# A change to a kernel

A Trainium2 kernel in raw Bass. Each change is traced through the code before it is run; then its result is given, and at the end why.

## The kernel

This version passes the check below. Parts that the changes do not touch are left out, as marked.

~~~python
from contextlib import ExitStack
import concourse.bass as bass
from concourse import mybir
ALU = mybir.AluOpType
ACT = mybir.ActivationFunctionType
AX = mybir.AxisListType
F32 = mybir.dt.float32
BF16 = mybir.dt.bfloat16
FP16 = mybir.dt.float16
F32R = mybir.dt.float32r
I32 = mybir.dt.int32
P = 128
EPS = 1e-5
def ceil_div(a, b):
    return -(-a // b)
def gnn_moe(nc, x, src, dst, W1T, b1, W2T, b2, Wd1T, bd1, Wd2T, bd2, Wd3T, bd3, gate_w, gate_i,
            w1, w2, out):
    N, D = x.shape
    E = src.shape[0]
    HID, LAT = W1T.shape[1], W2T.shape[1]
    DEC1, DEC2 = Wd1T.shape[1], Wd2T.shape[1]
    T, TOPK = gate_w.shape
    NE, _, FF = w1.shape
    KD, KF = D // P, FF // P
    CH = ceil_div(N, P)
    TAIL = N - (CH - 1) * P
    NP = CH * P
    TC = T // P
    GROUP = 2
    WINDOW = 12
    COLS = CH * WINDOW
    BATCH = 8
    BG = BATCH // GROUP
    ROWT = 4
    ROWG = ROWT // GROUP
    ROWS = ceil_div(E, ROWT * P)
    TILES = ROWS * ROWT
    GROUPS = TILES // GROUP
    NBATCH = ceil_div(TILES, BATCH)
    WIDE = 44
    WIDE_LAST = 2 * WINDOW
    SLOTS = 160
    MORE = SLOTS - P
    J = TC * TOPK
    RING = 4
    BUILD_BANKS = 4
    NWIN = ceil_div(N, WINDOW)
    FULL = E // (ROWT * P)
    LEFT = E - FULL * ROWT * P
    NO_SOURCE = 8191
    FULL_BATCHES = NBATCH - 1
    LAST_GROUPS = GROUPS - FULL_BATCHES * BG
    assert CH * WIDE <= 512 and T % P == 0 and ROWS <= P and N - 1 + WINDOW <= NP and NWIN * WINDOW <= NP
    assert RING == BUILD_BANKS and LEFT > 0 and ROWS == FULL + 1
    FEATURES = 3
    HEAD = 24
    assert (NBATCH - 1 - HEAD) % BUILD_BANKS == 0 and HEAD % BUILD_BANKS == 0 and HEAD > 2 * CH + FEATURES - 1
    SPANS = [(a, min(512, NP - a)) for a in range(0, NP, 512)]
    CHUNKS = [(a // P, (a + n) // P) for a, n in SPANS]
    assert len(SPANS) == 3 and SPANS[0][1] == T
    ctx = ExitStack()
    with ctx:
        def sb(name, shape, dt=F32):
            return ctx.enter_context(nc.sbuf_tensor(name, shape, dt))
        def sb2(name, shape, dt, second):
            with nc.sbuf_tensor(name, shape, dt) as first:
                pass
            size = first.bytes() // P // 4
            return first, sb(second, [P, size], F32R)
        def sem(name):
            return ctx.enter_context(nc.semaphore(name))
        bank = [ctx.enter_context(nc.psum_tensor(f"bank{i}", [P, 512], F32)) for i in range(8)]
        x_sb = sb("x_sb", [P, CH, D])
# ... lines 74 to 85 left out
        ew1, ew1_r = sb2("ew1", [P, NE, KD, FF], F32, "ew1_r")
        ew2, ew2_r = sb2("ew2", [P, NE, KF, D], F32, "ew2_r")
        at, at_r = sb2("at", [P, CH, NP], BF16, "at_r")
        at2, at2_r = sb2("at2", [P, CH, NP], BF16, "at2_r")
        at_flat = at[:, :, :].rearrange("p c n -> p (c n)").bitcast(F32)
        at2_flat = at2[:, :, :].rearrange("p c n -> p (c n)").bitcast(F32)
# ... lines 92 to 96 left out
        W_HI = 3
        w1_len, w2_len = KD * FF, KF * D
        w_hi = at_r[:, 0:W_HI * (w1_len + w2_len)].rearrange("p (b n) -> p b n", b=W_HI)
        hidden = at2_r[:, 0:4 * KF * T].rearrange("p (b h k t) -> p b h k t", b=2, h=2, k=KF)
        w1_lo = ew1_r[:, :].rearrange("p (e k n) -> p e k n", e=NE, k=KD)
        w2_lo = ew2_r[:, :].rearrange("p (e k n) -> p e k n", e=NE, k=KF)
        ring, ring_r = sb2("ring", [P, RING * BATCH * (P + COLS)], BF16, "ring_r")
# ... lines 104 to 111 left out
        H_RAW = 3
# ... lines 113 to 115 left out
        TP = NBATCH * BATCH
# ... lines 117 to 121 left out
        DIFFS = 6
# ... lines 123 to 125 left out
        SHARED = [b for b in range(1, NBATCH) if b % 6 != 0]
# ... lines 127 to 144 left out
        xn = sb("xn", [P, 2, D])
        SWEPT = 4
        sweep = xn[:, :, :].rearrange("p a n -> p (a n)").bitcast(BF16).rearrange("p (i n) -> p i n", i=SWEPT)
        XG = 3
        xg = ring_flat[:, 0:XG * 2 * D].rearrange("p (b h n) -> p b h n", b=XG, h=2)
        hs_raw = ring_flat[:, XG * 2 * D:XG * 2 * D + 2 * KF * SLOTS // 2].rearrange("p (k t) -> p k t", k=KF)
        hs = at2_r[:, 3 * NP:3 * NP + 4 * KF * SLOTS].rearrange("p (b h k t) -> p b h k t", b=2, h=2, k=KF)
        y_out = at2_flat[:, 0:4 * D].rearrange("p (b h n) -> p b h n", b=2, h=2)
        y_got = at_flat[:, 0:J * D].rearrange("p (j n) -> p j n", j=J)
        rank_hot = ring[:, 5 * NP:5 * NP + J * SLOTS].bitcast(FP16).rearrange("p (j n) -> p j n", j=J)
# ... lines 155 to 157 left out
        before = sb("before", [P, P], BF16)
        token_no = sb("token_no", [P, TC])
        ident = sb("ident", [P, P])
# ... lines 161 to 170 left out
        rstd = sb("rstd", [P, 2, CH])
# ... lines 172 to 187 left out
        x2_rows = nc.dram_tensor("x2_rows", [T, D], F32).ap()
        y_rows = nc.dram_tensor("y_rows", [NE * SLOTS, D], F32).ap()
# ... lines 190 to 196 left out
        s_ew = sem("s_ew")
# ... lines 198 to 257 left out
        s_rstd2 = sem("s_rstd2")
        s_xn2 = sem("s_xn2")
        s_xn2T = sem("s_xn2T")
# ... lines 261 to 271 left out
        s_x2_stored = [sem(f"s_x2_stored{i}") for i in range(2)]
# ... lines 273 to 276 left out
        s_whi_act = sem("s_whi_act")
# ... lines 278 to 281 left out
        s_down_sp = sem("s_down_sp")
# ... lines 283 to 297 left out
        NCONST = 14
        PAD_ROW = (ROWS - 1) // 32 * 32
        NWG = 11
        HALF = ceil_div(CH, 2)
        HALVES = [(0, HALF), (HALF, CH)]
        H2_BANK = [3, 7, 3]
        D1_BANK = [3, 2, 3]
        def is_slow(eng):
            eng.wait_ge(s_slow, 1)
            _, (v,) = nc.values_load_multi_w_load_instructions(
                slow_i[0:1, 0:1], engines=[eng.engine], min_val=0, max_val=1,
                skip_runtime_bounds_check_because="the flag is clamped to 0 and 1 when it is made")
            return v
        def is_path(eng, which):
            eng.wait_ge(s_path, 2)
            _, (v,) = nc.values_load_multi_w_load_instructions(
                path_i[0:1, which:which + 1], engines=[eng.engine], min_val=0, max_val=1,
                skip_runtime_bounds_check_because="the flag is 0 or 1")
            return v
        def weights(e):
            return [ew1[:, e].rearrange("p k n -> p (k n)"), ew2[:, e].rearrange("p k n -> p (k n)")]
        def weights_lo(e):
            return [ew1_r[:, e * w1_len:(e + 1) * w1_len], ew2_r[:, e * w2_len:(e + 1) * w2_len]]
        def weights_hi(e):
            return [w_hi[:, e % W_HI, 0:w1_len], w_hi[:, e % W_HI, w1_len:]]
        def load_edges(eng, k, a):
            eng.dma_start(edges[0:FULL, k, :],
                          a[0:FULL * rowlen].rearrange("(r e) -> r e", e=rowlen)).then_inc(s_edges, 16)
            eng.dma_start(edges[FULL:ROWS, k, 0:LEFT],
                          a[FULL * rowlen:E].rearrange("(a e) -> a e", a=1)).then_inc(s_edges, 16)
        @block.sync
        def _(sp):
            sp.wait_ge(s_edge_pad, 2)
            load_edges(sp, 0, src)
            for c in range(CH):
                n = P if c < CH - 1 else TAIL
                if n < P:
                    sp.wait_ge(s_xpad, 1)
                sp.dma_start(x_sb[0:n, c, :], x[c * P:c * P + n, :]).then_inc(s_x[c], 16)
            sp.dma_start(w1t_sb[:, :, :], W1T.rearrange("(k p) n -> p k n", p=P)).then_inc(s_wg, 16)
            sp.dma_start(w2t_sb[:, :], W2T).then_inc(s_wg, 16)
# ... lines 339 to 350 left out
            for e in range(NE):
                sp.dma_start(ew1[:, e], w1[e].rearrange("(k p) n -> p k n", p=P)).then_inc(s_ew, 16)
                sp.dma_start(ew2[:, e], w2[e].rearrange("(k p) n -> p k n", p=P)).then_inc(s_ew, 16)
            def store_rest():
                for c in range(TC, CH):
                    n = P if c < CH - 1 else TAIL
                    sp.wait_ge(s_x2, c + 1)
                    sp.dma_start(out[c * P:c * P + n, :], x_sb[0:n, c, :]).then_inc(s_out_rest, 16)
            dense = is_path(sp, 0)
            with sp.If(dense != 0):
                store_rest()
                for c in range(TC):
                    sp.wait_ge(s_acc, TC * (NE - 1) + c + 1)
                    sp.dma_start(out[c * P:(c + 1) * P, :], x_sb[:, c, :]).then_inc(s_out, 16)
                sp.wait_ge(s_out_rest, 16 * (CH - TC))
                sp.wait_ge(s_out, 16 * TC)
            sparse = is_path(sp, 1)
            with sp.If(sparse != 0):
                for c in range(TC):
                    sp.wait_ge(s_xn2, c + 1)
                    sp.dma_start(x2_rows[c * P:(c + 1) * P, :], xn[:, c % 2]).then_inc(s_x2_stored[c % 2], 16)
                store_rest()
                for e in range(NE):
                    r = e * SLOTS
                    sp.wait_ge(s_y, e + 1)
                    sp.dma_start(y_rows[r:r + P, :], y_out[:, e % 2, 0]).then_inc(s_y_stored[e % 2], 16)
                    sp.wait_ge(s_y_more, e + 1)
                    sp.dma_start(y_rows[r + P:r + SLOTS, :], y_out[0:MORE, e % 2, 1]).then_inc(s_y_stored[e % 2], 16)
                for c in range(TC):
                    sp.wait_ge(s_done, c + 1)
                    sp.dma_start(out[c * P:(c + 1) * P, :], x_sb[:, c, :]).then_inc(s_out, 16)
                sp.wait_ge(s_out_rest, 16 * (CH - TC))
                sp.wait_ge(s_out, 16 * TC)
        @block.gpsimd
        def _(pool):
            nc.gpsimd.memset(ident[:, :], 0.0).then_inc(s_const, 1)
            nc.gpsimd.memset(ident_bf[:, :], 0.0).then_inc(s_const, 1)
            pool.wait_ge(s_const, 2)
            for m in (ident, ident_bf):
                nc.gpsimd.affine_select(out=m[:, :], in_=m[:, :], compare_op=ALU.not_equal, fill=1.0, base=0,
# ... lines 391 to 400 left out
            nc.gpsimd.memset(chosen[:, J], 0.0).then_inc(s_const, 1)
            pool.wait_ge(s_const, 11)
            nc.gpsimd.affine_select(out=before[:, :], in_=ones_bf[:, :], compare_op=ALU.is_gt, fill=0.0, base=0,
                                    pattern=[[1, P]], channel_multiplier=-1).then_inc(s_const, 1)
            nc.gpsimd.memset(b2_sb[:, :], 0.0).then_inc(s_const, 1)
            nc.gpsimd.memset(zeros_bf[:, :], 0.0).then_inc(s_const, 1)
            nc.gpsimd.memset(x_sb[:, CH - 1, :], 0.0).then_inc(s_xpad, 1)
            nc.gpsimd.memset(at_flat, 0.0).then_inc(s_at_zero, 1)
            pool.wait_ge(s_lo, 1)
            for i, b in enumerate(SHARED):
                if i >= DIFFS:
                    pool.wait_ge(s_ready, SHARED[i - DIFFS] + 1)
                nc.gpsimd.tensor_tensor(diff[:, i % DIFFS], iota_lanes[:, :].unsqueeze(1).to_broadcast([P, BATCH, P]),
                                        src_lo[:, b * BATCH:(b + 1) * BATCH].unsqueeze(2).to_broadcast([P, BATCH, P]),
                                        ALU.subtract).then_inc(s_diff, 1)
            pool.wait_ge(s_agg1, len(SPANS))
            nc.gpsimd.memset(part3[:, :, LAT:], 0.0).then_inc(s_q2_pad, 1)
            pool.wait_ge(s_ew, 16 * 2 * NE)
            pool.wait_ge(s_agg2, len(SPANS))
            for e in range(2):
                for w, hi in zip(weights(e), weights_hi(e)):
                    nc.gpsimd.tensor_copy(hi, w).then_inc(s_whi, 1)
            dense = is_path(pool, 0)
            with pool.If(dense != 0):
                for e in range(2, NE):
                    if e >= W_HI:
                        pool.wait_ge(s_down, TC * (e - W_HI + 1))
                    for w, hi in zip(weights(e), weights_hi(e)):
                        nc.gpsimd.tensor_copy(hi, w).then_inc(s_whi, 1)
            sparse = is_path(pool, 1)
            with pool.If(sparse != 0):
                def gather(e):
                    if e >= XG:
                        pool.wait_ge(s_xgT, 2 * (e - XG + 1))
                    nc.gpsimd.indirect_dma_start(xg[:, e % XG, 0], None, x2_rows,
                                                 bass.IndirectOffsetOnAxis(rows_i[:, e:e + 1].bitcast(mybir.dt.uint32), 0)
                                                 ).then_inc(s_gathered[e % XG], 16)
                    nc.gpsimd.indirect_dma_start(xg[0:MORE, e % XG, 1], None, x2_rows,
                                                 bass.IndirectOffsetOnAxis(more_i[:, e:e + 1].bitcast(mybir.dt.uint32), 0)
                                                 ).then_inc(s_gathered[e % XG], 16)
                pool.wait_ge(s_rows_i, 2)
                for i in range(2):
                    pool.wait_ge(s_x2_stored[i], 16 * TC // 2)
                for e in range(XG):
                    gather(e)
# ... lines 446 to 448 left out
                for i in range(2):
                    pool.wait_ge(s_y_stored[i], 32 * NE // 2)
                for j in range(J):
                    nc.gpsimd.indirect_dma_start(y_got[:, j], None, y_rows,
# ... lines 453 to 455 left out
        def _(dve):
            chain = [0]
            def link(ins):
                chain[0] += 1
                ins.then_inc(s_dve, 1)
                dve.wait_ge(s_dve, chain[0])
# ... lines 462 to 479 left out
            def by_tile(bank_, width=TILES):
                return bank_[:, 0:width].rearrange("p (t r) -> p r t", t=ROWT)
# ... lines 482 to 504 left out
            def one_hots(slot, lo, hi, lanes, i_diff=None):
                n = BATCH
                if i_diff is None:
                    v.tensor_tensor(hot_src[:, slot], iota_lanes[:, :].unsqueeze(1).to_broadcast([P, n, P]),
                                    lo.unsqueeze(2).to_broadcast([P, n, P]), ALU.is_equal)
                else:
                    dve.wait_ge(s_diff, i_diff + 1)
                    v.tensor_scalar(hot_src[:, slot], diff[:, i_diff % DIFFS], 0.0, None, ALU.is_equal)
                return v.tensor_tensor(hot_dst[:, slot], lanes.unsqueeze(1).to_broadcast([P, n, COLS]),
                                       hi.unsqueeze(2).to_broadcast([P, n, COLS]), ALU.is_equal)
# ... lines 515 to 567 left out
                    def again(ins):
                        turn[0] += 1
                        ins.then_inc(s_gen_dve, 1)
                        dve.wait_ge(s_gen_dve, w * steps + turn[0])
# ... lines 572 to 614 left out
            def route(ins):
                routed[0] += 1
                ins.then_inc(s_route, 1)
                dve.wait_ge(s_route, routed[0])
# ... lines 619 to 637 left out
            def scale_sum1(i):
                a, n = SPANS[i]
                dve.wait_ge(s_dinv_row, i + 1)
                dve.wait_ge(s_agg1, i + 1)
                v.tensor_tensor(h1t[:, a:a + n], bank[4 + i][:, 0:n], dinv_row[:, a:a + n], ALU.mult).then_inc(s_agg1s, 1)
            def scale_h2(i):
                a, b = CHUNKS[i]
                dve.wait_ge(s_h2, i + 1)
                v.tensor_tensor(g2[:, a:b], bank[H2_BANK[i]][:, 0:(b - a) * LAT].rearrange("p (c n) -> p c n", n=LAT),
                                dinv_col[:, a:b].unsqueeze(2).to_broadcast([P, b - a, LAT]), ALU.mult).then_inc(s_g2, 1)
            def rest_h2(i):
                a, b = CHUNKS[i]
                dve.wait_ge(s_g2, i + 1)
                dve.wait_ge(s_q0, i + 1)
                v.tensor_tensor(rest2[:, a:b], g2[:, a:b], part2[:, a:b, 0:LAT], ALU.subtract).then_inc(s_q0r, 1)
            def third_h2(i):
                a, b = CHUNKS[i]
                dve.wait_ge(s_q0r, i + 1)
                dve.wait_ge(s_q1, i + 1)
                v.tensor_tensor(part3[:, a:b, 0:LAT], rest2[:, a:b], part2[:, a:b, LAT:2 * LAT], ALU.subtract).then_inc(s_q2, 1)
# ... lines 658 to 669 left out
            dve.wait_ge(s_rows_sum, 1)
            v.tensor_copy(rows_i[:, :], bank[0][:, 0:NE]).then_inc(s_rows_i, 1)
            v.tensor_copy(more_i[:, :], bank[0][0:MORE, NE:2 * NE]).then_inc(s_rows_i, 1)
            for i, (a, n) in enumerate(SPANS):
                dve.wait_ge(s_agg2, i + 1)
                v.tensor_tensor(zt[:, a:a + n], bank[4 + i][:, 0:n], dinv_row[:, a:a + n], ALU.mult).then_inc(s_agg2s, 1)
            def weights_rest(e):
                dve.wait_ge(s_whi, 2 * (e + 1))
                second_parts(e)
            def second_parts(e):
                for w, hi, lo in zip(weights(e), weights_hi(e), weights_lo(e)):
                    v.tensor_tensor(lo, w, hi.bitcast(F32), ALU.subtract).then_inc(s_wlo, 1)
            def hidden_rest(i):
                e, k = divmod(i, KF)
                dve.wait_ge(s_hhi, i + 1)
                v.tensor_tensor(hidden[:, e % 2, 1, k], h_raw[:, i % H_RAW], hidden[:, e % 2, 0, k].bitcast(F32),
                                ALU.subtract).then_inc(s_hlo, 1)
            def tokens_rest(c):
                dve.wait_ge(s_xn2t, c + 1)
                v.tensor_tensor(xn2t_lo[:, :, c * P:(c + 1) * P], bank[2 + c % 2][:, :].rearrange("p (k n) -> p k n", k=KD),
                                xn2t[:, :, c * P:(c + 1) * P].bitcast(F32), ALU.subtract).then_inc(s_xn2l, 1)
            for c in range(CH):
                dve.wait_ge(s_d3, c + 1)
                v.tensor_tensor(x_sb[:, c], x_sb[:, c], bank[4 + c % 4][:, 0:D], ALU.add).then_inc(s_x2, 1)
                if c < TC:
                    dve.wait_ge(s_x2, c + 1)
                    link(v.bn_stats(stats[:, c], x_sb[:, c]))
                    ins = v.bn_aggr(mv[:, c], stats[:, c])
                    if c == TC - 1:
# ... lines 699 to 702 left out
                        v.scalar_tensor_tensor(rstd[:, 1, 0:TC], mv[:, 0:TC, 0], -1.0, rstd[:, 0, 0:TC],
                                               ALU.mult, ALU.mult).then_inc(s_rstd2, 1)
                if c == TC + 1:
                    weights_rest(0)
            weights_rest(1)
            dense = is_path(dve, 0)
            with dve.If(dense != 0):
                for c in range(TC):
                    tokens_rest(c)
# ... lines 712 to 722 left out
                                               ALU.mult, ALU.add).then_inc(s_acc, 1)
                        if e + 1 < NE and c < KF:
                            hidden_rest(KF * (e + 1) + c)
            sparse = is_path(dve, 1)
            with dve.If(sparse != 0):
                def gathered_rest(e):
                    for i in range(2):
                        dve.wait_ge(s_xg_hi, 2 * e + i + 1)
                        v.tensor_tensor(xg_t[:, e % 2, 1, 2 * i:2 * i + 2],
                                        bank[i][:, 0:2 * SLOTS].rearrange("p (k t) -> p k t", k=2),
                                        xg_t[:, e % 2, 0, 2 * i:2 * i + 2].bitcast(F32), ALU.subtract).then_inc(s_xg_lo, 1)
                gathered_rest(0)
                gathered_rest(1)
                for e in range(NE):
                    dve.wait_ge(s_hs_hi, e + 1)
                    v.tensor_tensor(hs[:, e % 2, 1], hs_raw, hs[:, e % 2, 0].bitcast(F32), ALU.subtract).then_inc(s_hs_lo, 1)
                    if e + 2 < NE:
                        dve.wait_ge(s_whi_act, 2 * (e + 1))
                        second_parts(e + 2)
                        gathered_rest(e + 2)
                    dve.wait_ge(s_down_sp, 2 * e + 1)
                    if e >= 2:
                        dve.wait_ge(s_y_stored[e % 2], 32 * (e // 2))
# ... lines 746 to 754 left out
        def _(act):
            act.wait_ge(s_edge_pad, 2)
            load_edges(act, 1, dst)
            def swept(i):
                if i >= SWEPT:
                    act.wait_ge(s_sum if i - SWEPT < CH else s_square, (i - SWEPT) % CH + 1)
                return sweep[:, i % SWEPT]
            act.wait_ge(s_const, NCONST)
            nc.scalar.activation(table_use[:, :], one[:, :], ACT.Sqrt)
            for c in range(CH):
                act.wait_ge(s_x[c], 16)
                nc.scalar.activation(swept(c), x_sb[:, c], ACT.Identity, accum_out=sums[:, 0, c:c + 1]).then_inc(s_sum, 1)
            act.wait_ge(s_mean, 1)
            for c in range(CH):
                nc.scalar.activation(swept(CH + c), x_sb[:, c], ACT.Square, bias=neg_mean[:, c:c + 1],
                                     accum_out=sums[:, 1, c:c + 1]).then_inc(s_square, 1)
            def normalise(c):
                if c >= 2:
                    act.wait_ge(s_xnT, c - 1)
                nc.scalar.activation(xn[:, c % 2], x_sb[:, c], ACT.Identity, scale=rstd[:, 0, c:c + 1],
                                     bias=rstd[:, 1, c:c + 1]).then_inc(s_xn, 1)
            def keep_transposed(c):
                act.wait_ge(s_xnT, c + 1)
                nc.scalar.copy(xnt[:, :, c * P:(c + 1) * P],
                               bank[4 + c % 2][:, :].rearrange("p (k n) -> p k n", k=KD)).then_inc(s_xnt, 1)
            def keep_h(c):
                act.wait_ge(s_h, c + 1)
                nc.scalar.copy(h_sb[:, c], bank[6 + c % 2][:, 0:HID]).then_inc(s_hsb, 1)
            def columns(b, n, wide=WIDE):
                return nc.values_load_multi_w_load_instructions(
                    column_i[0:1, bass.ds(b, n)], engines=[act.engine], min_val=0, max_val=NP - wide,
                    skip_runtime_bounds_check_because="columns are kept in the matrix when they are made")[1]
            def place(b, j, column, wide=WIDE):
                act.wait_ge(s_summed, b + 1)
                if not (isinstance(b, int) and b == 0):
                    act.wait_ge(s_placed, b)
                nc.scalar.copy(at[:, :, bass.ds(column, wide)],
                               bank[j][:, 0:CH * wide].rearrange("p (c n) -> p c n", c=CH)).then_inc(s_placed, 1)
# ... lines 793 to 825 left out
            for c in range(CH):
                nc.scalar.activation(part[:, 0, c], h_sb[:, c], ACT.Copy, scale=dinv_col[:, c:c + 1]).then_inc(s_p0, 1)
            for i, (a, b) in enumerate(HALVES):
                act.wait_ge(s_r0, i + 1)
# ... lines 830 to 833 left out
            def finish_h1(i):
                a, n = SPANS[i]
                act.wait_ge(s_agg1s, i + 1)
                nc.scalar.activation(h1t[:, a:a + n], h1t[:, a:a + n], ACT.Relu, bias=b1_sb[:, :]).then_inc(s_h1t, 1)
            def first_h2(i):
                a, b = CHUNKS[i]
                act.wait_ge(s_g2, i + 1)
                nc.scalar.copy(part2[:, a:b, 0:LAT], h_sb[:, a:b, 0:LAT]).then_inc(s_q0, 1)
            def second_h2(i):
                a, b = CHUNKS[i]
                act.wait_ge(s_q0r, i + 1)
                nc.scalar.copy(part2[:, a:b, LAT:2 * LAT], rest2[:, a:b]).then_inc(s_q1, 1)
# ... lines 846 to 854 left out
            def finish_z(i):
                a, n = SPANS[i]
                act.wait_ge(s_agg2s, i + 1)
                nc.scalar.activation(zt[:, a:a + n], zt[:, a:a + n], ACT.Identity, bias=b2_sb[:, :]).then_inc(s_zt, 1)
            def finish_y1(i):
                a, n = SPANS[i]
                act.wait_ge(s_d1, i + 1)
                nc.scalar.activation(y1t[:, a:a + n], bank[D1_BANK[i]][:, 0:n], ACT.Relu, bias=bd1_sb[:, :]).then_inc(s_y1, 1)
            def finish_y2(i):
                a, n = SPANS[i]
                for k in range(2):
                    act.wait_ge(s_d2, 2 * i + k + 1)
                    nc.scalar.activation(y2t[:, k, a:a + n], bank[k][:, 0:n], ACT.Relu, bias=bd2_sb[:, k:k + 1]).then_inc(s_y2, 1)
            def normalise_tokens(c):
                nc.scalar.activation(xn[:, c % 2], x_sb[:, c], ACT.Identity, scale=rstd[:, 0, c:c + 1],
                                     bias=rstd[:, 1, c:c + 1]).then_inc(s_xn2, 1)
            def keep_tokens(c):
                act.wait_ge(s_xn2T, c + 1)
                nc.scalar.copy(xn2t[:, :, c * P:(c + 1) * P],
                               bank[2 + c % 2][:, :].rearrange("p (k n) -> p k n", k=KD)).then_inc(s_xn2t, 1)
            finish_z(0)
            finish_y1(0)
            finish_z(1)
            finish_y1(1)
            finish_y2(0)
            finish_z(2)
            finish_y1(2)
            finish_y2(1)
            finish_y2(2)
            act.wait_ge(s_mv2, 1)
            nc.scalar.activation(rstd[:, 1, 0:TC], mv[:, 0:TC, 1], ACT.Sqrt, bias=eps[:, :]).then_inc(s_std2, 1)
            dense = is_path(act, 0)
            with act.If(dense != 0):
                act.wait_ge(s_rstd2, 1)
                normalise_tokens(0)
                normalise_tokens(1)
                for c in range(TC):
                    keep_tokens(c)
                    if c + 2 < TC:
                        act.wait_ge(s_xn2T, c + 1)
                        normalise_tokens(c + 2)
                for e in range(NE):
                    for k in range(KF):
                        i = KF * e + k
# ... lines 899 to 903 left out
                        if e >= 2:
                            act.wait_ge(s_down, TC * (e - 1))
                        nc.scalar.copy(hidden[:, e % 2, 0, k], h_raw[:, i % H_RAW]).then_inc(s_hhi, 1)
            sparse = is_path(act, 1)
            with act.If(sparse != 0):
                def keep_gathered(e):
                    if e >= 2:
                        act.wait_ge(s_up_sp, e - 1)
                    for i in range(2):
                        act.wait_ge(s_xgT, 2 * e + i + 1)
                        nc.scalar.copy(xg_t[:, e % 2, 0, 2 * i:2 * i + 2],
                                       bank[i][:, 0:2 * SLOTS].rearrange("p (k t) -> p k t", k=2)).then_inc(s_xg_hi, 1)
                def first_parts(e):
                    if e >= W_HI:
                        act.wait_ge(s_down_sp, 2 * (e - W_HI + 1))
                    for w, hi in zip(weights(e), weights_hi(e)):
                        nc.scalar.copy(hi, w).then_inc(s_whi_act, 1)
                act.wait_ge(s_rstd2, 1)
                for c in range(TC):
                    if c >= 2:
                        act.wait_ge(s_x2_stored[c % 2], 16 * (c // 2))
                    normalise_tokens(c)
                first_parts(2)
                keep_gathered(0)
                keep_gathered(1)
                for e in range(NE):
# ... lines 930 to 935 left out
                    if e >= 2:
                        act.wait_ge(s_down_sp, 2 * (e - 1))
                    nc.scalar.copy(hs[:, e % 2, 0], hs_raw).then_inc(s_hs_hi, 1)
                    if e >= 1 and e + 2 < NE:
                        first_parts(e + 2)
                    if e + 2 < NE:
                        keep_gathered(e + 2)
                    act.wait_ge(s_down_sp, 2 * e + 2)
                    if e >= 2:
                        act.wait_ge(s_y_stored[e % 2], 32 * (e // 2))
                    nc.scalar.copy(y_out[0:MORE, e % 2, 1], bank[5 + 2 * (e % 2)][0:MORE, 0:D]).then_inc(s_y_more, 1)
        @block.tensor
        def _(pe):
# ... lines 949 to 960 left out
            def transpose_features(c):
                pe.wait_ge(s_xn, c + 1)
                if c >= 2:
                    pe.wait_ge(s_xnt, c - 1)
                for k in range(KD):
                    last = nc.tensor.transpose(bank[4 + c % 2][:, k * P:(k + 1) * P], xn[:, c % 2, k * P:(k + 1) * P], ident[:, :])
                last.then_inc(s_xnT, 1)
            def project(c):
                if c == 0:
                    pe.wait_ge(s_wg, 16 * NWG)
                pe.wait_ge(s_xnt, c + 1)
                if c >= 2:
                    pe.wait_ge(s_hsb, c - 1)
                for k in range(KD):
                    last = mm(bank[6 + c % 2][:, 0:HID], xnt[:, k, c * P:(c + 1) * P], w1t_sb[:, k],
                              start=(k == 0), stop=(k == KD - 1))
                last.then_inc(s_h, 1)
# ... lines 978 to 1030 left out
            def degrees(counts):
                for c in range(CH):
                    for s in range(CH):
                        mm(bank[3][:, c:c + 1], counts[:, s, c * P:(c + 1) * P], ones_bf[:, 0:1],
                           start=False, stop=False)
# ... lines 1036 to 1046 left out
            def neighbours(parts, wait_part, done, after_span, before_last=None):
                def add(counts, k, s, spans):
                    for i in spans:
                        a, n = SPANS[i]
                        mm(bank[4 + i][:, 0:n], parts[k][:, s], counts[:, s, a:a + n],
                           start=(counts is at and k == 0 and s == 0), stop=False)
                def add_own(k, c, stop=False):
                    i = c * P // 512
                    return mm(bank[4 + i][:, c * P - SPANS[i][0]:(c + 1) * P - SPANS[i][0]], parts[k][:, c], ident_bf[:, :],
                              start=False, stop=stop)
                last_k = len(parts) - 1
                for k in range(last_k):
                    for s in range(CH):
                        wait_part(k, s)
                        add(at, k, s, range(len(SPANS)))
                        if k or s:
                            add_own(k, s)
                    if k == 0:
                        add_own(k, 0)
                        with pe.If(slow != 0):
                            for kk in range(len(parts)):
                                for s in range(CH):
                                    wait_part(kk, s)
                                    add(at2, kk, s, range(len(SPANS)))
                if before_last:
                    before_last()
                for i, (a, b) in enumerate(CHUNKS):
                    for s in range(CH):
                        wait_part(last_k, s)
                        add(at, last_k, s, [i])
                    for c in range(a, b):
                        last = add_own(last_k, c, stop=(c == b - 1))
                    last.then_inc(done, 1)
                    after_span(i)
            def wait_part1(k, s):
                if k == 0:
                    pe.wait_ge(s_p0, s + 1)
                else:
                    pe.wait_ge(s_p1 if k == 1 else s_p2, 1 if s < HALF else 2)
            def product_h2(i):
                a, b = CHUNKS[i]
                pe.wait_ge(s_h1t, i + 1)
                if i == 2:
                    pe.wait_ge(s_g2, 1)
                for c in range(a, b):
                    last = mm(bank[H2_BANK[i]][:, (c - a) * LAT:(c - a + 1) * LAT], h1t[:, c * P:(c + 1) * P], w2t_sb[:, :],
                              start=True, stop=True)
                last.then_inc(s_h2, 1)
            def rank_assignments():
                pe.wait_ge(s_chosen, 1)
                mm(bank[7][:, 0:(J + 1) * NE], before[:, :], chosen[:, :, :].rearrange("p j e -> p (j e)"), start=True, stop=False)
                for j in range(J):
                    last = mm(bank[7][:, (j + 1) * NE:(J + 1) * NE].rearrange("p (a e) -> p a e", e=NE), ones_bf[:, :],
                              chosen[:, j:j + 1].to_broadcast([P, J - j, NE]), start=False, stop=(j == J - 1))
                last.then_inc(s_ranks, 1)
            def rows_of_slots():
                pe.wait_ge(s_rank_hot, J + 1)
                for a, b, at_col in ((0, P, 0), (P, SLOTS, NE)):
                    for j in range(J):
                        last = mm(bank[0][0:b - a, at_col:at_col + NE], rank_hot[:, j, a:b], chosen_token[:, j],
                                  start=(j == 0), stop=(j == J - 1))
                last.then_inc(s_rows_sum, 1)
            neighbours([part[:, 0], part[:, 1], part[:, 2]], wait_part1, s_agg1,
                       lambda i: product_h2(0) if i == 1 else None, before_last=rank_assignments)
            product_h2(1)
            product_h2(2)
            pe.wait_ge(s_dinv_row, len(SPANS))
            rows_of_slots()
            def wait_part2(k, s):
                span = s * P // 512
                if k == 0:
                    pe.wait_ge(s_q1, span + 1)
                else:
                    pe.wait_ge(s_q2, span + 1)
                    pe.wait_ge(s_q2_pad, 1)
            def decode1(i):
                a, n = SPANS[i]
                pe.wait_ge(s_zt, i + 1)
                if i == 2:
                    pe.wait_ge(s_y1, 1)
                mm(bank[D1_BANK[i]][:, 0:n], wd1t_sb[:, :], zt[:, a:a + n], start=True, stop=True).then_inc(s_d1, 1)
            def decode2(i):
                a, n = SPANS[i]
                pe.wait_ge(s_y1, i + 1)
                for k in range(2):
                    if i >= 1:
                        pe.wait_ge(s_y2, 2 * (i - 1) + k + 1)
                    mm(bank[k][:, 0:n], wd2t_sb[:, k * P:(k + 1) * P], y1t[:, a:a + n], start=True, stop=True).then_inc(s_d2, 1)
            def decode3(c):
                pe.wait_ge(s_y2, 2 * (c * P // 512) + 2)
                if c == 0:
                    pe.wait_ge(s_agg2s, len(SPANS))
                if c >= 4:
                    pe.wait_ge(s_x2, c - 3)
                for k in range(2):
                    last = mm(bank[4 + c % 4][:, 0:D], y2t[:, k, c * P:(c + 1) * P], wd3t_sb[:, k], start=(k == 0), stop=(k == 1))
                last.then_inc(s_d3, 1)
            def transpose_tokens(c):
                pe.wait_ge(s_xn2, c + 1)
                if c < 2:
                    pe.wait_ge(s_y1, 3)
                else:
                    pe.wait_ge(s_xn2l, c - 1)
                for k in range(KD):
                    last = nc.tensor.transpose(bank[2 + c % 2][:, k * P:(k + 1) * P], xn[:, c % 2, k * P:(k + 1) * P], ident[:, :])
                last.then_inc(s_xn2T, 1)
            neighbours([part2, part3], wait_part2, s_agg2, lambda i: decode1(0) if i == 1 else None)
            decode2(0)
            decode1(1)
            decode1(2)
            for c in range(CH):
                if c == 2:
                    decode2(1)
                if c == 3:
                    decode2(2)
                decode3(c)
            def product(acc, lhs, rhs, cuts):
                passes = [(k, a, b) for k in range(cuts) for a, b in ((0, 0), (0, 1), (1, 0))]
                for i, (k, a, b) in enumerate(passes):
                    last = mm(acc, lhs(a, k), rhs(b, k), start=(i == 0), stop=(i == len(passes) - 1))
                return last
            dense = is_path(pe, 0)
            with pe.If(dense != 0):
                for c in range(TC):
                    transpose_tokens(c)
                pe.wait_ge(s_xn2l, TC)
                pe.wait_ge(s_x2, CH)
                def up(e):
                    w1_hi = weights_hi(e)[0].rearrange("p (k n) -> p k n", k=KD)
                    pe.wait_ge(s_wlo, 2 * (e + 1))
                    for m in range(KF):
                        i = KF * e + m
                        if i >= 4:
                            pe.wait_ge(s_gelu, i - 3)
                        product(bank[i % 4][:, 0:T], lambda a, k: (w1_lo[:, e] if a else w1_hi)[:, k, m * P:(m + 1) * P],
                                lambda b, k: (xn2t_lo if b else xn2t)[:, k], KD).then_inc(s_up, 1)
                up(0)
                for e in range(NE):
                    if e + 1 < NE:
                        up(e + 1)
                    w2_hi = weights_hi(e)[1].rearrange("p (k n) -> p k n", k=KF)
                    pe.wait_ge(s_hlo, KF * (e + 1))
                    for c in range(TC):
                        i = e * TC + c
                        if i >= 4:
                            pe.wait_ge(s_acc, i - 3)
                        product(bank[4 + i % 4][:, 0:D], lambda a, k: hidden[:, e % 2, a, k, c * P:(c + 1) * P],
                                lambda b, k: (w2_lo[:, e] if b else w2_hi)[:, k], KF).then_inc(s_down, 1)
            sparse = is_path(pe, 1)
            with pe.If(sparse != 0):
                def transpose_gathered(e):
                    pe.wait_ge(s_gathered[e % XG], 32 * (e // XG + 1))
                    for i in range(2):
                        if e >= 1:
                            pe.wait_ge(s_xg_lo, 2 * (e - 1) + i + 1)
                        for k in range(2 * i, 2 * i + 2):
                            o = (k - 2 * i) * SLOTS
                            nc.tensor.transpose(bank[i][:, o:o + P], xg[:, e % XG, 0, k * P:(k + 1) * P], ident[:, :])
                            last = nc.tensor.transpose(bank[i][:, o + P:o + SLOTS], xg[0:MORE, e % XG, 1, k * P:(k + 1) * P],
                                                       ident[0:MORE, 0:MORE])
                        last.then_inc(s_xgT, 1)
                def up_slots(e):
                    w1_hi = weights_hi(e)[0].rearrange("p (k n) -> p k n", k=KD)
                    pe.wait_ge(s_wlo, 2 * (e + 1))
                    pe.wait_ge(s_xg_lo, 2 * (e + 1))
                    if e >= 2:
                        pe.wait_ge(s_gelu_sp, e - 1)
                    for m in range(KF):
                        last = product(bank[2 + e % 2][:, m * SLOTS:(m + 1) * SLOTS],
                                       lambda a, k: (w1_lo[:, e] if a else w1_hi)[:, k, m * P:(m + 1) * P],
                                       lambda b, k: xg_t[:, e % 2, b, k], KD)
                    last.then_inc(s_up_sp, 1)
                def down_slots(e):
                    w2_hi = weights_hi(e)[1].rearrange("p (k n) -> p k n", k=KF)
                    pe.wait_ge(s_hs_lo, e + 1)
                    for i, (a, b) in enumerate(((0, P), (P, SLOTS))):
                        if e >= 2:
                            pe.wait_ge(s_y_more if i else s_y, e - 1)
                        product(bank[4 + 2 * (e % 2) + i][0:b - a, 0:D], lambda h, k: hs[:, e % 2, h, k, a:b],
                                lambda h, k: (w2_lo[:, e] if h else w2_hi)[:, k], KF).then_inc(s_down_sp, 1)
                pe.wait_ge(s_x2, CH)
                transpose_gathered(0)
# ... lines 1229 to 1236 left out
def kernel(x, src, dst, L0_gnn_W1, L0_gnn_b1, L0_gnn_W2, L0_gnn_b2, L0_gnn_Wd1, L0_gnn_bd1, L0_gnn_Wd2,
# ... lines 1238 to 1251 left out
    for name, a in given.items():
        a = np.ascontiguousarray(a)
        arrays[f"in_{name}"] = a
        args[name] = nc.dram_tensor(f"in_{name}", a.shape, mybir.dt.from_np(a.dtype), kind="ExternalInput").ap()
    out = nc.dram_tensor("out", arrays["in_x"].shape, F32, kind="ExternalOutput").ap()
# ... lines 1257 to 1260 left out
~~~

## The check

Each version is built for the chip and then run in the instruction-level simulator with its race detector on. The run must end, and the outputs must be finite and agree with the reference within bounds. A version can fail by a data race, a semaphore race, a deadlock, NaN or inf, wrong values, a read of memory that it has not written, or a refusal by the build. The simulator fills memory that was never written with NaN and refuses most reads of bytes that still belong to an earlier tile.

## Change 1, to the kernel above

~~~diff
--- before.py
+++ after.py
@@ -97,6 +97,7 @@
         W_HI = 3
         w1_len, w2_len = KD * FF, KF * D
         w_hi = at_r[:, 0:W_HI * (w1_len + w2_len)].rearrange("p (b n) -> p b n", b=W_HI)
+        w_hi_more = at2_r[:, 4 * D:4 * D + w1_len + w2_len]
         hidden = at2_r[:, 0:4 * KF * T].rearrange("p (b h k t) -> p b h k t", b=2, h=2, k=KF)
         w1_lo = ew1_r[:, :].rearrange("p (e k n) -> p e k n", e=NE, k=KD)
         w2_lo = ew2_r[:, :].rearrange("p (e k n) -> p e k n", e=NE, k=KF)
@@ -148,7 +149,8 @@
         XG = 3
         xg = ring_flat[:, 0:XG * 2 * D].rearrange("p (b h n) -> p b h n", b=XG, h=2)
         hs_raw = ring_flat[:, XG * 2 * D:XG * 2 * D + 2 * KF * SLOTS // 2].rearrange("p (k t) -> p k t", k=KF)
-        hs = at2_r[:, 3 * NP:3 * NP + 4 * KF * SLOTS].rearrange("p (b h k t) -> p b h k t", b=2, h=2, k=KF)
+        hs = at2_r[:, 4 * NP:4 * NP + 4 * KF * SLOTS].rearrange("p (b h k t) -> p b h k t", b=2, h=2, k=KF)
+        x2_more = at2_flat[:, 3 * NP:3 * NP + 2 * D].rearrange("p (b n) -> p b n", b=2)
         y_out = at2_flat[:, 0:4 * D].rearrange("p (b h n) -> p b h n", b=2, h=2)
         y_got = at_flat[:, 0:J * D].rearrange("p (j n) -> p j n", j=J)
         rank_hot = ring[:, 5 * NP:5 * NP + J * SLOTS].bitcast(FP16).rearrange("p (j n) -> p j n", j=J)
@@ -318,8 +320,11 @@
             return [ew1[:, e].rearrange("p k n -> p (k n)"), ew2[:, e].rearrange("p k n -> p (k n)")]
         def weights_lo(e):
             return [ew1_r[:, e * w1_len:(e + 1) * w1_len], ew2_r[:, e * w2_len:(e + 1) * w2_len]]
-        def weights_hi(e):
-            return [w_hi[:, e % W_HI, 0:w1_len], w_hi[:, e % W_HI, w1_len:]]
+        def weights_hi(e, slots=W_HI):
+            place = w_hi[:, e % slots] if e % slots < W_HI else w_hi_more
+            return [place[:, 0:w1_len], place[:, w1_len:]]
+        def normal(c):
+            return xn[:, c] if c < 2 else x2_more[:, c - 2]
         def load_edges(eng, k, a):
             eng.dma_start(edges[0:FULL, k, :],
                           a[0:FULL * rowlen].rearrange("(r e) -> r e", e=rowlen)).then_inc(s_edges, 16)
@@ -368,7 +373,7 @@
             with sp.If(sparse != 0):
                 for c in range(TC):
                     sp.wait_ge(s_xn2, c + 1)
-                    sp.dma_start(x2_rows[c * P:(c + 1) * P, :], xn[:, c % 2]).then_inc(s_x2_stored[c % 2], 16)
+                    sp.dma_start(x2_rows[c * P:(c + 1) * P, :], normal(c)).then_inc(s_x2_stored[c % 2], 16)
                 store_rest()
                 for e in range(NE):
                     r = e * SLOTS
@@ -415,19 +420,18 @@
                                         ALU.subtract).then_inc(s_diff, 1)
             pool.wait_ge(s_agg1, len(SPANS))
             nc.gpsimd.memset(part3[:, :, LAT:], 0.0).then_inc(s_q2_pad, 1)
+            dense, sparse = is_path(pool, 0), is_path(pool, 1)
             pool.wait_ge(s_ew, 16 * 2 * NE)
             pool.wait_ge(s_agg2, len(SPANS))
             for e in range(2):
                 for w, hi in zip(weights(e), weights_hi(e)):
                     nc.gpsimd.tensor_copy(hi, w).then_inc(s_whi, 1)
-            dense = is_path(pool, 0)
             with pool.If(dense != 0):
                 for e in range(2, NE):
                     if e >= W_HI:
                         pool.wait_ge(s_down, TC * (e - W_HI + 1))
                     for w, hi in zip(weights(e), weights_hi(e)):
                         nc.gpsimd.tensor_copy(hi, w).then_inc(s_whi, 1)
-            sparse = is_path(pool, 1)
             with pool.If(sparse != 0):
                 def gather(e):
                     if e >= XG:
@@ -670,14 +674,15 @@
             dve.wait_ge(s_rows_sum, 1)
             v.tensor_copy(rows_i[:, :], bank[0][:, 0:NE]).then_inc(s_rows_i, 1)
             v.tensor_copy(more_i[:, :], bank[0][0:MORE, NE:2 * NE]).then_inc(s_rows_i, 1)
+            dense, sparse = is_path(dve, 0), is_path(dve, 1)
             for i, (a, n) in enumerate(SPANS):
                 dve.wait_ge(s_agg2, i + 1)
                 v.tensor_tensor(zt[:, a:a + n], bank[4 + i][:, 0:n], dinv_row[:, a:a + n], ALU.mult).then_inc(s_agg2s, 1)
             def weights_rest(e):
                 dve.wait_ge(s_whi, 2 * (e + 1))
                 second_parts(e)
-            def second_parts(e):
-                for w, hi, lo in zip(weights(e), weights_hi(e), weights_lo(e)):
+            def second_parts(e, slots=W_HI):
+                for w, hi, lo in zip(weights(e), weights_hi(e, slots), weights_lo(e)):
                     v.tensor_tensor(lo, w, hi.bitcast(F32), ALU.subtract).then_inc(s_wlo, 1)
             def hidden_rest(i):
                 e, k = divmod(i, KF)
@@ -705,7 +710,6 @@
                 if c == TC + 1:
                     weights_rest(0)
             weights_rest(1)
-            dense = is_path(dve, 0)
             with dve.If(dense != 0):
                 for c in range(TC):
                     tokens_rest(c)
@@ -723,7 +727,6 @@
                                                ALU.mult, ALU.add).then_inc(s_acc, 1)
                         if e + 1 < NE and c < KF:
                             hidden_rest(KF * (e + 1) + c)
-            sparse = is_path(dve, 1)
             with dve.If(sparse != 0):
                 def gathered_rest(e):
                     for i in range(2):
@@ -738,7 +741,7 @@
                     v.tensor_tensor(hs[:, e % 2, 1], hs_raw, hs[:, e % 2, 0].bitcast(F32), ALU.subtract).then_inc(s_hs_lo, 1)
                     if e + 2 < NE:
                         dve.wait_ge(s_whi_act, 2 * (e + 1))
-                        second_parts(e + 2)
+                        second_parts(e + 2, W_HI + 1)
                         gathered_rest(e + 2)
                     dve.wait_ge(s_down_sp, 2 * e + 1)
                     if e >= 2:
@@ -866,12 +869,13 @@
                     act.wait_ge(s_d2, 2 * i + k + 1)
                     nc.scalar.activation(y2t[:, k, a:a + n], bank[k][:, 0:n], ACT.Relu, bias=bd2_sb[:, k:k + 1]).then_inc(s_y2, 1)
             def normalise_tokens(c):
-                nc.scalar.activation(xn[:, c % 2], x_sb[:, c], ACT.Identity, scale=rstd[:, 0, c:c + 1],
+                nc.scalar.activation(normal(c), x_sb[:, c], ACT.Identity, scale=rstd[:, 0, c:c + 1],
                                      bias=rstd[:, 1, c:c + 1]).then_inc(s_xn2, 1)
             def keep_tokens(c):
                 act.wait_ge(s_xn2T, c + 1)
                 nc.scalar.copy(xn2t[:, :, c * P:(c + 1) * P],
                                bank[2 + c % 2][:, :].rearrange("p (k n) -> p k n", k=KD)).then_inc(s_xn2t, 1)
+            dense, sparse = is_path(act, 0), is_path(act, 1)
             finish_z(0)
             finish_y1(0)
             finish_z(1)
@@ -880,19 +884,15 @@
             finish_z(2)
             finish_y1(2)
             finish_y2(1)
-            finish_y2(2)
             act.wait_ge(s_mv2, 1)
             nc.scalar.activation(rstd[:, 1, 0:TC], mv[:, 0:TC, 1], ACT.Sqrt, bias=eps[:, :]).then_inc(s_std2, 1)
-            dense = is_path(act, 0)
+            act.wait_ge(s_rstd2, 1)
+            for c in range(TC):
+                normalise_tokens(c)
+            finish_y2(2)
             with act.If(dense != 0):
-                act.wait_ge(s_rstd2, 1)
-                normalise_tokens(0)
-                normalise_tokens(1)
                 for c in range(TC):
                     keep_tokens(c)
-                    if c + 2 < TC:
-                        act.wait_ge(s_xn2T, c + 1)
-                        normalise_tokens(c + 2)
                 for e in range(NE):
                     for k in range(KF):
                         i = KF * e + k
@@ -904,7 +904,6 @@
                         if e >= 2:
                             act.wait_ge(s_down, TC * (e - 1))
                         nc.scalar.copy(hidden[:, e % 2, 0, k], h_raw[:, i % H_RAW]).then_inc(s_hhi, 1)
-            sparse = is_path(act, 1)
             with act.If(sparse != 0):
                 def keep_gathered(e):
                     if e >= 2:
@@ -914,15 +913,11 @@
                         nc.scalar.copy(xg_t[:, e % 2, 0, 2 * i:2 * i + 2],
                                        bank[i][:, 0:2 * SLOTS].rearrange("p (k t) -> p k t", k=2)).then_inc(s_xg_hi, 1)
                 def first_parts(e):
-                    if e >= W_HI:
-                        act.wait_ge(s_down_sp, 2 * (e - W_HI + 1))
-                    for w, hi in zip(weights(e), weights_hi(e)):
+                    if e >= W_HI + 1:
+                        act.wait_ge(s_down_sp, 2 * (e - W_HI))
+                    for w, hi in zip(weights(e), weights_hi(e, W_HI + 1)):
                         nc.scalar.copy(hi, w).then_inc(s_whi_act, 1)
-                act.wait_ge(s_rstd2, 1)
-                for c in range(TC):
-                    if c >= 2:
-                        act.wait_ge(s_x2_stored[c % 2], 16 * (c // 2))
-                    normalise_tokens(c)
+                act.wait_ge(s_ew, 16 * 2 * NE)
                 first_parts(2)
                 keep_gathered(0)
                 keep_gathered(1)
@@ -936,8 +931,8 @@
                     if e >= 2:
                         act.wait_ge(s_down_sp, 2 * (e - 1))
                     nc.scalar.copy(hs[:, e % 2, 0], hs_raw).then_inc(s_hs_hi, 1)
-                    if e >= 1 and e + 2 < NE:
-                        first_parts(e + 2)
+                    if e + 3 < NE:
+                        first_parts(e + 3)
                     if e + 2 < NE:
                         keep_gathered(e + 2)
                     act.wait_ge(s_down_sp, 2 * e + 2)
@@ -1110,6 +1105,7 @@
                        lambda i: product_h2(0) if i == 1 else None, before_last=rank_assignments)
             product_h2(1)
             product_h2(2)
+            dense, sparse = is_path(pe, 0), is_path(pe, 1)
             pe.wait_ge(s_dinv_row, len(SPANS))
             rows_of_slots()
             def wait_part2(k, s):
@@ -1148,24 +1144,23 @@
                 else:
                     pe.wait_ge(s_xn2l, c - 1)
                 for k in range(KD):
-                    last = nc.tensor.transpose(bank[2 + c % 2][:, k * P:(k + 1) * P], xn[:, c % 2, k * P:(k + 1) * P], ident[:, :])
+                    last = nc.tensor.transpose(bank[2 + c % 2][:, k * P:(k + 1) * P], normal(c)[:, k * P:(k + 1) * P], ident[:, :])
                 last.then_inc(s_xn2T, 1)
             neighbours([part2, part3], wait_part2, s_agg2, lambda i: decode1(0) if i == 1 else None)
             decode2(0)
             decode1(1)
             decode1(2)
             for c in range(CH):
-                if c == 2:
+                if c == TC - 1:
                     decode2(1)
-                if c == 3:
+                decode3(c)
+                if c == TC:
                     decode2(2)
-                decode3(c)
             def product(acc, lhs, rhs, cuts):
                 passes = [(k, a, b) for k in range(cuts) for a, b in ((0, 0), (0, 1), (1, 0))]
                 for i, (k, a, b) in enumerate(passes):
                     last = mm(acc, lhs(a, k), rhs(b, k), start=(i == 0), stop=(i == len(passes) - 1))
                 return last
-            dense = is_path(pe, 0)
             with pe.If(dense != 0):
                 for c in range(TC):
                     transpose_tokens(c)
@@ -1192,7 +1187,6 @@
                             pe.wait_ge(s_acc, i - 3)
                         product(bank[4 + i % 4][:, 0:D], lambda a, k: hidden[:, e % 2, a, k, c * P:(c + 1) * P],
                                 lambda b, k: (w2_lo[:, e] if b else w2_hi)[:, k], KF).then_inc(s_down, 1)
-            sparse = is_path(pe, 1)
             with pe.If(sparse != 0):
                 def transpose_gathered(e):
                     pe.wait_ge(s_gathered[e % XG], 32 * (e // XG + 1))
@@ -1206,7 +1200,7 @@
                                                        ident[0:MORE, 0:MORE])
                         last.then_inc(s_xgT, 1)
                 def up_slots(e):
-                    w1_hi = weights_hi(e)[0].rearrange("p (k n) -> p k n", k=KD)
+                    w1_hi = weights_hi(e, W_HI + 1)[0].rearrange("p (k n) -> p k n", k=KD)
                     pe.wait_ge(s_wlo, 2 * (e + 1))
                     pe.wait_ge(s_xg_lo, 2 * (e + 1))
                     if e >= 2:
@@ -1217,7 +1211,7 @@
                                        lambda b, k: xg_t[:, e % 2, b, k], KD)
                     last.then_inc(s_up_sp, 1)
                 def down_slots(e):
-                    w2_hi = weights_hi(e)[1].rearrange("p (k n) -> p k n", k=KF)
+                    w2_hi = weights_hi(e, W_HI + 1)[1].rearrange("p (k n) -> p k n", k=KF)
                     pe.wait_ge(s_hs_lo, e + 1)
                     for i, (a, b) in enumerate(((0, P), (P, SLOTS))):
                         if e >= 2:
~~~

### Trace

**Step 1, the hunks in order.**
- `w_hi_more` is a new view of `at2_r`. `hs` moves from `3*NP` to `4*NP`, and `x2_more` is new on `at2_flat` at `3*NP`.
- `weights_hi` gains `slots`. `normal(c)` gives `xn` for c<2 and `x2_more` above that.
- SP stores `normal(c)`.
- Pool, DVE, ACT and PE load both path flags earlier.
- `second_parts` gains `slots`, and the sparse DVE call uses 4.
- ACT normalises all tokens before `finish_y2(2)` and outside the branches. The waits on `s_xn2T` and on `s_x2_stored` disappear.
- `first_parts` uses four slots, gains a wait on `s_ew`, and runs one expert further ahead.
- PE moves `decode2(1)` and `decode2(2)`, reads `normal(c)`, and uses four slots in `up_slots` and `down_slots`.

**Step 2, sizes.** `SPANS[0][1] == T` gives T=512 and TC=4. The bank views with `KD` blocks of P allow D=512, KD=4. Three spans need CH of at least 9, and `HEAD > 2 * CH + FEATURES - 1` allows at most 10. `w_hi` needs 3072*KF words in CH*NP/2. FF is not printed; the largest fit is KF=2 with CH=10, NP=1280, where `at_r` and `at2_r` have 6400 words. That tightest case is traced: w1_len=w2_len=1024.

**Step 3, the map of at2 in words.** `y_out` is 0 to 2048. `w_hi_more` is 2048 to 4096. `x2_more` is 3840 to 4864. `hs` is 5120 to 6400, ending exactly at the end. So nothing is out of bounds, but `x2_more[:, 0]` and `w_hi_more` share words 3840 to 4096. `hidden`, 0 to 4096, shares the same words on the dense path.

**Step 4, can `first_parts(3)` overwrite token chunk 2 before it is stored?** The write is at e=0, after `keep_gathered(0)` on ACT. That waits for `s_xgT`, whose transposes wait for `s_gathered`. Those gathers follow Pool's `pool.wait_ge(s_x2_stored[i], 16 * TC // 2)`, which is 32 on each semaphore. Each semaphore gets exactly two stores of 16, so 32 means both have fully landed; the Trainium skill's DMA page says that only the full count does. The overlap is closed by that wait.

**Step 5, the same overlap on the dense path.** Words 3840 to 4096 are `hidden[:, 1, 1, 1]`, written by DVE for e=1. That needs `s_hhi` from work on `up(1)`, which PE issues after `pe.wait_ge(s_xn2l, TC)`, hence after all four transposes were consumed. Ordered. Definitions of `xn2t_lo`, `h_raw` and `xg_t` are left out, so whether one of them lies on words 4096 to 6400 cannot be told.

**Step 6, is at2 still being read as a count matrix when `x2_more` is written?** PE reads `at2` under `slow` inside `neighbours`. `normalise_tokens` comes after `act.wait_ge(s_rstd2, 1)`, which follows DVE's use of `s_d3` 4, raised by matmuls issued after the second `neighbours`. Matmuls complete in program order, as the Trainium skill states for TensorE. Ordered. ACT writes each chunk before SP or PE reads it through `s_xn2` at c+1.

**Step 7, removed waits.** The old ACT waits on `s_xn2T` and `s_x2_stored` protected reuse of the two `xn` halves. There are now four distinct places, so there is no reuse. Bank reuse on dense keeps `pe.wait_ge(s_xn2l, c - 1)`. The early write to `xn` comes long after the feature transposes, ordered through `s_d3`.

**Step 8, does the reordering of PE and ACT deadlock?**
- PE runs decode2(0), decode1(1), decode1(2), decode3(0..2), decode2(1), decode3(3), decode3(4), decode2(2), decode3(5..9).
- decode3(0) to decode3(3) need `s_y2` 2, from `finish_y2(0)`. decode2(1) needs `s_y1` 2 and `s_y2` 1, 2. decode3(4) needs `s_y2` 4, from `finish_y2(1)`, which ACT issues before `s_mv2`.
- `s_mv2` needs DVE at c=3, hence `s_d3` 4, and that needs nothing later on ACT. DVE then needs `s_std2`, which ACT gives right after `s_mv2`.
- After `s_rstd2` ACT normalises and does `finish_y2(2)`, waiting for `s_d2` 5 and 6 from decode2(2). decode2(2) needs `s_y1` 3 and `s_y2` 3, 4, all given. decode3(8) then needs `s_y2` 6.
- DVE at c=5 waits on Pool's `s_whi`, which needs only `s_agg2`, `s_ew` and the path flags.

No cycle. Banks 0 and 1 are rewritten by decode2(1) and decode2(2) only after their `s_y2` waits.

**Step 9, the early flags.** Each `is_path` waits for `s_path` 2. The increments are left out. PE now waits before `rows_of_slots()`, so a flag depending on `s_rows_sum` would block; its natural source is the ranks made in `before_last=rank_assignments`, issued earlier. DVE loads its flags after both copies to `rows_i` and `more_i`. Nothing printed makes the flags depend on later work. Holding a loaded value across later branches is what `slow` already requires across the second `neighbours`.

**Step 10, four weight slots, with an example of NE=8.** Pool fills experts 0 and 1, whose slots agree modulo 3 and 4. ACT does first_parts(2), then 3 at e=0, 4 at e=1, and 7 at e=4. DVE at e waits `s_whi_act` 2(e+1): 2 for expert 2, 4 for expert 3, 12 for expert 7; ACT makes 2*6=12.

Slot reuse: first_parts(4) waits `s_down_sp` 2, meaning expert 0 is down; first_parts(7) waits 8, meaning expert 3 is down. The end of the previous ACT iteration already waited for 2e, so this adds no new block. `down_slots` and `up_slots` use the same modulus. Dense calls keep modulus 3 on both sides.

**Step 11, other operands.** `first_parts(2)` reads weights after `act.wait_ge(s_ew, 16 * 2 * NE)`, the full total. It writes words 4096 to 6144 of `at_r`, which PE finished with before `s_agg2s`. `y_got` overwrites slots 0 and 1 only after all `s_y_stored`. `w_hi_more` is F32R written by a ScalarE copy, like `w_hi`; `normal(c)` is F32 like `xn`. The SBUF operands that the change touches all start at partition 0. Lines 446 to 448, 930 to 935 and 1229 to 1236 are left out.

**Step 12, weighing.** No fault follows from the printed lines. The riskiest access is `first_parts(3)` over the stored tokens, closed by Pool's wait for 32 on each `s_x2_stored`. What remains is an unseen alias in at2 or an unseen source of `s_path`. The forecast is that the version passes.

Verdict before the run: it passes the check (chance of passing: 82 in 100).

### Result

The version passed the check.

## Why change 1 passed

A near version failed with a data race:

~~~text
RaceCondition: Single-core race (core 0)
READ(ew1) without proper synchronization with prior op WRITE(ew1) that updates s_ew to 80, but this READ only waited on s_ew >= 0. The prior op is SDMA packets on HWDGE queue of SP (qSPDynamicHW) engines 0,1,2,3,4,5,6,7,8,9,10,11,12,13,14,15 (#29 on engine 0).
Prior Instruction I-84 :  SP DMACopy out=[dt.float32@ew1_set+2048:[[8192, 128], [256, 4], [1, 256]]] in=[dt.float32@in_w1_set+262144:[[256, 128], [32768, 4], [1, 256]]] queue=qSPDynamicHW mode=Copy oob_is_err=True cce_op=AluOpType.bypass single_packet=False ant_dge_precooked=True  update:S[s_ew]+=16
[cut]
~~~

From that version to this one:

~~~diff
--- before.py
+++ after.py
@@ -918,4 +918,5 @@
                     for w, hi in zip(weights(e), weights_hi(e, W_HI + 1)):
                         nc.scalar.copy(hi, w).then_inc(s_whi_act, 1)
+                act.wait_ge(s_ew, 16 * 2 * NE)
                 first_parts(2)
                 keep_gathered(0)
~~~

The change breaks most easily where ACT first reads a weight that SP loads. The earlier sparse branch ran `act.wait_ge(s_x2_stored[c % 2], 16 * (c // 2))` for c = 2 and 3, before `first_parts(2)`. Those semaphores come from stores that SP issues after the `ew1` and `ew2` loads. By the Trainium skill's DMA page, a semaphore increment lands only after every earlier write from that SDMA engine. The message lists engines 0 to 15 for the load, and a 128-row store also uses 16, so the wait likely covered the weights by side effect.

The change deletes it with the normalise loop. What remains before `first_parts(2)` does not stand in: `s_rstd2` is raised at c = 3, before DVE's `weights_rest(0)` waits on Pool, and `finish_y2(2)` waits only on PE.

The near version lacks `act.wait_ge(s_ew, 16 * 2 * NE)`. Its message names I-84, which takes `s_ew` to 80: the fifth load, `ew1` of expert 2 (offset 2048 = 2 × 1024). The reader is not named; likely it is ACT's `nc.scalar.copy(hi, w)` in `first_parts(2)`. The rule is the message's: a read must be properly synchronized with the prior write, here by a wait on `s_ew`, the semaphore of that write. The added wait demands the full total, so every expert has landed, and DVE inherits the order through `s_whi_act`.

On a chip. No chip run of this version is shown, and a pass in the simulator leaves that open.

The trace in hindsight. The forecast was right. Step 11 decided it: it quotes `act.wait_ge(s_ew, 16 * 2 * NE)` as "the full total". 

Step 7 is incomplete: it credits the removed waits with "reuse of the two `xn` halves" and misses that the `s_x2_stored` wait likely also ordered the weight loads. Step 12 therefore ranked the token overlap as riskiest, while the near run broke on the weights.

Step 9 rests on left-out increments of `s_path`. Step 11's "slots 0 and 1" for `y_got` rests on TOPK, which is not printed. The message fixes FF = 256, so step 2's KF = 2 and then CH = 10 hold. The pass settles the doubts about at2 aliases and `s_path` for the checker's run only.

To carry over. When a change deletes a wait on a later DMA of a queue, check which earlier loads of that queue it also ordered, and that each reader left behind waits on the load's own semaphore for its full count, or inherits the order through an increment of an engine that did.
